# A change to a kernel

A Trainium2 kernel in raw Bass. Each change is traced through the code before it is run; then its result is given, and at the end why.

## The inputs

From the reference program:

~~~python
kernel_name = 'mk_gnn_ffn_d2_gnn_r32_024f51'
~~~

The reference program's inputs, by name, type and shape:

~~~text
x: float32 [3125, 256]
src: int32 [50000]
dst: int32 [50000]
edge_attr_32: float32 [50000, 32]
L0_gnn_We0: float32 [32, 64]
L0_gnn_be0: float32 [64]
L0_gnn_We1: float32 [32, 64]
L0_gnn_be1: float32 [64]
L0_gnn_Wo0: float32 [256]
L0_gnn_bo0: float32 []
L0_gnn_Wo1: float32 [256]
L0_gnn_bo1: float32 []
L0_gnn_Wg0: float32 [256, 256]
L0_gnn_as0: float32 [4, 64]
L0_gnn_ad0: float32 [4, 64]
L0_gnn_Wge0: float32 [64, 256]
L0_gnn_ae0: float32 [4, 64]
L0_gnn_bg0: float32 [256]
L0_gnn_Wg1: float32 [256, 256]
L0_gnn_as1: float32 [1, 256]
L0_gnn_ad1: float32 [1, 256]
L0_gnn_Wge1: float32 [64, 256]
L0_gnn_ae1: float32 [1, 256]
L0_gnn_bg1: float32 [256]
L0_ffn_gate_w: float32 [256, 8]
L0_ffn_gate_b: float32 [8]
L0_ffn_w1: float32 [8, 256, 1024]
L0_ffn_b1: float32 [8, 1024]
L0_ffn_w2: float32 [8, 1024, 256]
L0_ffn_b2: float32 [8, 256]
L1_gnn_lin_w: float32 [1, 256]
L1_gnn_lin_b: float32 [1]
L1_ffn_W_fx: float32 [256, 512]
L1_ffn_b_fx: float32 [512]
L1_ffn_W_x: float32 [256, 512]
L1_ffn_b_x: float32 [512]
L1_ffn_W_slice: float32 [64, 64]
L1_ffn_b_slice: float32 [64]
L1_ffn_W_q: float32 [64, 64]
L1_ffn_W_k: float32 [64, 64]
L1_ffn_W_v: float32 [64, 64]
L1_ffn_W_out: float32 [512, 256]
L1_ffn_b_out: float32 [256]
L1_ffn_temperature: float32 [1, 8, 1, 1]
~~~

## The kernel

This version passes the check below. Parts that the changes do not touch are left out, as marked.

~~~python
from contextlib import ExitStack
import concourse.bass as bass
from concourse import mybir
P = 128
N, E, D = 3125, 50000, 256
NB = -(-N // P)
NP = NB * P
RING = 14
ET = -(-(-(-E // P)) // RING) * RING
EP = ET * P
SPLIT = 9
ED, PH = 32, 64
# ... lines 13 to 25 left out
def after(count):
    return count + 1
class Linked:
    def __init__(self, eng, sem, base=0):
        self.eng, self.sem, self.base, self.n = eng, sem, base, 0
    def __call__(self, instruction):
        self.n += 1
        instruction.then_inc(self.sem, 1)
        self.eng.wait_ge(self.sem, after(self.base + self.n))
class Space:
# ... lines 36 to 45 left out
        for sem in self.sems:
            self.nc.gpsimd.sem_inc(sem, 1)
    def sb(self, name, shape, dt=F32):
        return self.ctx.enter_context(self.nc.sbuf_tensor(f"{self.tag}_{name}", shape, dt))
    def ps(self, name, shape=(P, 512), dt=F32):
        return self.ctx.enter_context(self.nc.psum_tensor(f"{self.tag}_{name}", list(shape), dt))
    def sem(self, name):
        self.sems.append(self.nc.alloc_semaphore(f"{self.tag}_{name}"))
        return self.sems[-1]
# ... lines 55 to 57 left out
def at(ap, i):
    s = ap[:, bass.ds(i, 1)] if len(ap.shape) == 2 else ap[:, bass.ds(i, 1), :]
    return s if len(ap.shape) == 2 else s.rearrange("p a f -> p (a f)")
# ... lines 61 to 95 left out
def graph_tables(nc, g, io):
    with ExitStack() as ctx:
# ... lines 98 to 109 left out
        loaded, linked, hot, used = s.sem("loaded"), s.sem("linked"), s.sem("hot"), s.sem("used")
# ... lines 111 to 121 left out
        with s.block() as block:
# ... lines 123 to 134 left out
            def _(dve):
# ... lines 136 to 152 left out
                def group(n, half):
                    dve.wait_ge(used, after(n))
# ... lines 155 to 157 left out
                    nc.vector.tensor_tensor(
# ... lines 159 to 161 left out
                        ALU.is_equal).then_inc(hot, 1)
# ... lines 163 to 195 left out
            def _(pe):
                pe.wait_ge(hot, after(1))
                nc.tensor.matmul(hist[:, 0:NB], zero16[:, :], oh_high[:, 0, :], start=True, stop=False,
                                 skip_group_check=True)
                def group(n, half):
                    pe.wait_ge(hot, after(n + 1))
# ... lines 202 to 204 left out
                    mm.then_inc(used, 1)
# ... lines 206 to 219 left out
def load_rows(eng, x, rows, came):
    for c, sem in enumerate(came):
        part = slice(c * ROWS_PART, (c + 1) * ROWS_PART)
        eng.dma_start(x[:, part, :], rows.rearrange("(b p) d -> p b d", p=P)[:, part, :]).then_inc(sem, 16)
def rows_sems(s):
    return [s.sem(f"rows{c}") for c in range(NB // ROWS_PART)]
class Norm:
# ... lines 227 to 231 left out
    def on_vector(self, dve, sem, x, came=()):
# ... lines 233 to 237 left out
        link = Linked(dve, sem, NB)
        for b in range(NB):
            last = dve.bn_aggr(self.pair[:, b, :], self.stats[:, b, :])
# ... lines 241 to 256 left out
def lagged(eng, step, ahead=1):
# ... lines 258 to 266 left out
def project_nodes(nc, g, io, layer, x_in, normalise):
    H = HEADS[layer]
    F = D // H
    W = D + 2 * H + 1
    with ExitStack() as ctx:
# ... lines 272 to 282 left out
        sums = s.sb("sums", [P, NB, 2 * H + 1])
# ... lines 284 to 287 left out
        wts, linked, link2, wready = (s.sem(n) for n in ("wts", "linked", "link2", "wready"))
# ... lines 289 to 293 left out
        with s.block() as block:
            @block.sync
            def _(sp):
# ... lines 297 to 302 left out
                def body(blocks):
                    for b, i, j in blocks:
                        sp.wait_ge(m_read[i], after(j + 1))
                        sp.dma_start(g.hx_rows[bass.ds(b * P, P), :], full[i][:, :]).then_inc(stored[i], 16)
# ... lines 307 to 313 left out
            def _(dve):
# ... lines 315 to 327 left out
                def feed(b, i, j):
# ... lines 329 to 332 left out
                    else:
                        dve.tensor_copy(xs[i][:, :], at(x, b)).then_inc(fed[i], 1)
                def step(block, following):
                    if following:
                        feed(*following)
                    b, i, j = block
                    dve.wait_ge(m_done[i], after(j + 1))
                    dve.wait_ge(stored[i], after(16 * j))
                    dve.tensor_copy(row[i][:, :, 0:F], prod_ps[i][:, 0:D].rearrange("p (h f) -> p h f", h=H))
                    dve.tensor_copy(at(sums, b), prod_ps[i][:, D:W]).then_inc(m_read[i], 1)
# ... lines 343 to 352 left out
                dve.tensor_copy(g.node_d[:, :, 0:H], sums[:, :, H:2 * H]).then_inc(summed, 1)
            @block.scalar
            def _(act):
                if normalise:
                    norm.on_scalar(act)
                def body(blocks):
                    for b, i, j in blocks:
# ... lines 360 to 363 left out
                        if normalise:
                            act.wait_ge(fed[i], after(j + 1))
                            act.dma_start(g.x_norm[bass.ds(b * P, P), :], xs[i][:, :]).then_inc(kept[i], 16)
                pairs(act, body)
                act.wait_ge(summed, after(1))
                act.activation(g.small_sb[:, :, 4], sums[:, :, 2 * H], ACT.Exp, bias=bo[:, 0:1]).then_inc(tabled, 1)
            @block.tensor
            def _(pe):
# ... lines 372 to 378 left out
                def step(block, following):
                    if following:
                        turn(*following)
                    b, i, j = block
                    pe.wait_ge(t_copied[i], after(j + 1))
                    pe.wait_ge(m_read[i], after(j))
                    for k in range(2):
                        mm = pe.matmul(prod_ps[i][:, 0:W], xt[i][:, k, :], w[:, k, :], start=(k == 0), stop=(k == 1))
                    mm.then_inc(m_done[i], 1)
                turn(0, 0, 0)
                lagged(pe, step)
def edge_terms(s, g, io, banks):
# ... lines 391 to 398 left out
    room, used = g.counts[:, :, :].rearrange("p b n -> p (b n)").bitcast(F32), [0]
    def part(width, rows=P):
# ... lines 401 to 407 left out
    wts, linked, ready, stored = (s.sem(n) for n in ("e_wts", "e_linked", "e_ready", "e_stored"))
# ... lines 409 to 411 left out
    def on_sync(sp):
        for n in range(2):
# ... lines 414 to 418 left out
            sp.dma_start(ae[lo:hi, :], io[f"L0_gnn_ae{n}"].rearrange("h f -> (h f)").rearrange(
                "(a n) -> a n", a=1).to_broadcast([PH, D])).then_inc(wts, 16)
# ... lines 421 to 426 left out
    def on_vector(dve):
        link = Linked(dve, linked)
# ... lines 429 to 435 left out
        dve.sem_inc(ready, 1)
# ... lines 437 to 448 left out
    def on_scalar(act):
        for r in range(ROUNDS):
# ... lines 451 to 453 left out
            act.activation(hid[0][r % 2], up[0][:, 0:WIDE], ACT.Relu, bias=be[:, 0:1]).then_inc(act_hid, 1)
            act.activation(hid[1][r % 2], up[1][:, 0:WIDE], ACT.Relu, bias=be[:, 0:1]).then_inc(act_hid, 1)
    def on_tensor(pe):
        pe.wait_ge(ready, after(1))
# ... lines 458 to 482 left out
def lookup(nc, g, layer):
    H = HEADS[layer]
# ... lines 485 to 487 left out
    CHUNK = 28
# ... lines 489 to 492 left out
    with ExitStack() as ctx:
        s = Space(nc, ctx, f"look{layer}")
        room, used = g.counts[:, SPLIT:, :].rearrange("p b n -> p (b n)"), [0]
# ... lines 496 to 499 left out
        hot = [part(CHUNK * P) for i in range(2)]
# ... lines 501 to 507 left out
        numbered, linked, tabled, masked, hotted, looked, multed, picked = (
            s.sem(n) for n in ("numbered", "linked", "tabled", "masked", "hotted", "looked", "multed", "picked"))
# ... lines 510 to 512 left out
        with s.block() as block:
# ... lines 514 to 522 left out
            def _(pool):
                pool.iota(lane[:, :], pattern=[[0, 1]], base=0, channel_multiplier=1,
                          allow_small_or_imprecise_dtypes=True).then_inc(numbered, 1)
                pool.memset(g.per_edge[:, :, :], 0.0).then_inc(numbered, 1)
            @block.vector
            def _(dve):
# ... lines 529 to 534 left out
                dve.tensor_tensor(pieces[:, 2, :], flat(rest), pieces[:, 1, :], ALU.subtract).then_inc(tabled, 1)
                dve.wait_ge(numbered, after(2))
                def spread(c):
# ... lines 538 to 540 left out
                    dve.tensor_scalar(hot[c % 2], low[c % 3], lane[:, 0:1], None, ALU.is_equal).then_inc(hotted, 1)
                    rows = slice(c * CHUNK, (c + 1) * CHUNK)
                    dve.tensor_tensor(mask[:, rows, :], g.count[:, 0:NB].unsqueeze(1).to_broadcast([P, CHUNK, NB]),
                                      high[:, rows].unsqueeze(2).to_broadcast([P, CHUNK, NB]),
                                      ALU.is_equal).then_inc(masked, 1)
# ... lines 546 to 586 left out
def counts_part(nc, g, io, c_sems, blocks, first_part):
    lo, hi = blocks
    with ExitStack() as ctx:
# ... lines 590 to 597 left out
        number = s.sb("number", [P, NP], F16)
# ... lines 599 to 603 left out
        numbered, linked, ready, diag = (s.sem(n) for n in ("numbered", "linked", "ready", "diag"))
        hot, used, summed, act_read, dve_read = c_sems
        edges = edge_terms(s, g, io, acc) if first_part else None
        with s.block() as block:
# ... lines 608 to 612 left out
            def _(pool):
                pool.iota(number[:, :], pattern=[[1, NP]], base=-HALF, channel_multiplier=0,
                          allow_small_or_imprecise_dtypes=True).then_inc(numbered, 1)
            def bounds(eng, b):
                return (eng.value_load(g.tiles[0:1, bass.ds(b, 1)], min_val=0, max_val=ET - 1),
                        eng.value_load(g.tiles[0:1, bass.ds(b + 1, 1)], min_val=0, max_val=ET - 1))
            @block.vector
            def _(dve):
# ... lines 621 to 626 left out
                dve.sem_inc(ready, 1)
                dve.wait_ge(numbered, after(1))
# ... lines 629 to 631 left out
                def step(t, b):
                    dve.wait_ge(used, after(t + b))
                    dve.tensor_scalar(at(oh_dst, (t + b) % DEPTH), count16[:, :], at(g.dst_f, t), at(g.minus_base, b),
                                      ALU.subtract, ALU.is_equal)
                    dve.tensor_scalar(at(oh_src, (t + b) % DEPTH), number[:, :], at(src_f, t), None,
                                      ALU.is_equal).then_inc(hot, 1)
                def block_sums(b, more):
                    first, last = bounds(dve, b)
# ... lines 640 to 671 left out
            def _(pe):
                if edges:
                    edges["tensor"](pe)
                    pe.sem_inc(used, DEPTH - 1)
                pe.wait_ge(ready, after(1))
                with pe.Fori(lo, hi) as b:
                    first, last = bounds(pe, b)
# ... lines 679 to 685 left out
                    with pe.Fori(first, last + 1) as t:
                        pe.wait_ge(hot, after(t + b + 1))
# ... lines 688 to 691 left out
                        mm.then_inc(used, 1)
# ... lines 693 to 696 left out
def edge_weights(nc, g, io, layer):
    H = HEADS[layer]
    first_head = sum(HEADS[:layer])
    chunks = [(c, min(P, ET - c)) for c in range(0, ET, P)]
    with ExitStack() as ctx:
# ... lines 702 to 705 left out
        before, here, tail = dsts[:, 0:ET], dsts[:, ET:], dsts[:, :].bitcast(F32)
        same, fresh = s.sb("same", [P, ET]), s.sb("fresh", [P, ET])
        rows = s.sb("rows", [P, 4, 2 * H])
# ... lines 709 to 715 left out
        loaded, linked = s.sem("loaded"), s.sem("linked")
# ... lines 717 to 719 left out
        weighed, exp_done, w_stored, turned_cols, copied_cols = (
            s.sem(n) for n in ("weighed", "exp_done", "w_stored", "turned_cols", "copied_cols"))
# ... lines 722 to 726 left out
        with s.block() as block:
# ... lines 728 to 744 left out
            def _(pool):
                pool.wait_ge(stored, after(16))
                for b in range(NB):
                    pool.indirect_dma_start(
                        out=ends[:, b, :], out_offset=None, in_=g.edge_scan,
                        in_offset=bass.IndirectOffsetOnAxis(ap=g.seg_end[:, b:b + 1], axis=0)).then_inc(gathered, 16)
# ... lines 751 to 756 left out
            def _(dve):
# ... lines 758 to 779 left out
                link(dve.tensor_tensor(same[:, :], before, here, ALU.is_equal))
                link(dve.tensor_scalar(fresh[:, :], same[:, :], -1.0, BIG, ALU.add, ALU.mult))
                link(dve.memset(rows[:, :, :], 0.0))
                link(dve.tensor_reduce(rows[:, 2, 0:1], same[:, :], AX, ALU.min))
                link(dve.tensor_copy(rows[:, 2, 1:2 * H], rows[:, 2, 0:1].to_broadcast([P, 2 * H - 1])))
                link(dve.tensor_scalar(rows[:, 3, :], rows[:, 2, :], -1.0, BIG, ALU.add, ALU.mult))
                link(dve.tensor_tensor(uh, uh, pe_all[:, :, 4:5].rearrange("p j a -> p a j").to_broadcast([P, H, ET]),
# ... lines 787 to 791 left out
                link(dve.tensor_copy(rows[:, 0, 0:H], pe_all[:, ET - 1, 0:H]))
                link(dve.tensor_copy(rows[:, 1, 0:H], pe_all[:, ET - 1, H:2 * H]))
# ... lines 794 to 806 left out
                link(dve.tensor_tensor(top[:, :, :], top[:, :, :], ends[:, :, 0:1].to_broadcast([P, NB, H]), ALU.add))
# ... lines 808 to 814 left out
                link(dve.tensor_tensor(self_v[:, :, :], self_v[:, :, :], fill[:, :, H:2 * H], ALU.subtract))
                dve.sem_inc(weighed, 1)
                dve.wait_ge(spread, after(16))
                for c in range(2 * H):
                    scan_sum(uh[:, 0, :], pe_all[:, :, c], 0.0)
                    link(dve.tensor_copy(rows[:, 0, c:c + 1], uh[:, 0, ET - 1:ET]))
# ... lines 821 to 825 left out
                link(dve.tensor_tensor(uh, uh, pe_all[:, :, H:2 * H].rearrange("p j h -> p h j"), ALU.subtract))
                dve.sem_inc(weighed, 1)
                for i, (c, n) in enumerate(chunks):
                    for h in range(H):
                        k = i * H + h
                        dve.wait_ge(turned_cols, after(k + 1))
                        dve.tensor_copy(g.w_cols[:, c:c + n, h], cols_ps[k % 2][:, 0:n]).then_inc(copied_cols, 1)
            @block.scalar
            def _(act):
                act.wait_ge(weighed, after(1))
                act.activation(g.w_self[:, :, 0:H], self_v[:, :, :], ACT.Exp).then_inc(exp_done, 1)
                act.wait_ge(weighed, after(2))
                act.activation(v[:, :].rearrange("p (j h) -> p h j", h=H), uh, ACT.Exp).then_inc(exp_done, 1)
            @block.tensor
            def _(pe):
                for n in range(2):
                    pe.wait_ge(summed_up, after(n + 1))
                    for k in range(4):
                        mm = pe.transpose(turn_ps[0:2 * H, k * P:(k + 1) * P], rows[:, k, :], g.ident[:, :])
                    mm.then_inc(transposed, 1)
                    pe.wait_ge(chained, after(n + 1))
                    for k in range(2):
                        mm = pe.transpose(back_ps[:, k * 2 * H:(k + 1) * 2 * H], chain[:, k, 0:P],
                                          g.ident[0:2 * H, 0:2 * H])
                    mm.then_inc(returned, 1)
                for i, (c, n) in enumerate(chunks):
                    pe.wait_ge(w_loaded[i], after(16))
                    for h in range(H):
                        k = i * H + h
                        if k >= 2:
                            pe.wait_ge(copied_cols, after(k - 1))
                        pe.transpose(cols_ps[k % 2][:, 0:n], by_tile[i][:, h:P * H:H],
                                     g.ident[0:n, 0:n]).then_inc(turned_cols, 1)
def aggregate(nc, g, io, layer, out_dram):
    H = HEADS[layer]
    F = D // H
    R = H * (F + 1)
    with ExitStack() as ctx:
# ... lines 864 to 872 stand in the diff
        zero = s.sb("zero", [P, P])
        acc, idle = s.ps("acc", (P, 2, 512)), s.ps("idle")
        yh = y[:, :].rearrange("p (h f) -> p h f", h=H)
        came = [s.pool_sem(f"came{k}") for k in range(RING)]
# ... lines 877 to 887 stand in the diff
        with s.block() as block:
            @block.gpsimd
            def _(pool):
                with pool.Fori(0, ET // (2 * RING)) as j:
                    for i in range(2):
                        pool.tensor_copy(now[i][:, :], g.src_i[:, bass.ds((2 * j + i) * RING, RING)]).then_inc(picked, 1)
                        pool.wait_ge(picked, after(2 * j + i + 1))
                        pool.sem_inc(gate, 1)
                        for q in range(RING // 2):
                            pool.wait_ge(freed, after((2 * j + i) * (RING // 2) + q + 1))
                            pool.sem_inc(gate, 1)
                            for k in (2 * q, 2 * q + 1):
                                pool.indirect_dma_start(
                                    out=ring[:, k, :], out_offset=None, in_=g.hx_rows,
                                    in_offset=bass.IndirectOffsetOnAxis(ap=now[i][:, k:k + 1], axis=0)
                                ).then_inc(came[k], 16)
            @block.sync
            def _(sp):
                with sp.Fori(0, ET // RING) as j:
                    for k in range(RING):
                        sp.wait_ge(came[k], 16 * (j + 1))
                        sp.sem_inc(in_order, 1)
            @block.scalar
            def _(act):
                act.dma_start(bias[:, :], across(io[f"L0_gnn_bg{layer}"], D)).then_inc(consts, 16)
                def load(b):
                    act.dma_start(own[:, :], g.hx_rows[bass.ds(b * P, P), :]).then_inc(loaded, 16)
                    for n, src in enumerate(residuals):
                        act.dma_start(res[:, n, :], src[bass.ds(b * P, P), :]).then_inc(loaded, 16)
# ... lines 917 to 952 stand in the diff
                dve.memset(zero[:, :], 0.0).then_inc(linked, 1)
# ... lines 954 to 980 stand in the diff
                    for n in range(1, len(residuals)):
                        link(dve.tensor_tensor(base, base, res[:, n, :], ALU.add))
                    dve.wait_ge(summed, after(b + 1))
                    dve.wait_ge(stored, after(16 * b))
                    for h in range(H):
                        cols = slice(h * (F + 1), (h + 1) * (F + 1))
                        looped = dve.scalar_tensor_tensor(
                            yh[:, h, :], own[:, cols], g.w_self[:, bass.ds(b, 1), h:h + 1].rearrange("p a f -> p (a f)"),
                            acc[:, bass.ds(b % 2, 1), cols].rearrange("p a f -> p (a f)"), ALU.mult, ALU.add)
                    link(looped)
                    dve.sem_inc(read, 1)
                    link(dve.reciprocal(inv[:, :], yh[:, :, F]))
                    if layer:
                        link(dve.scalar_tensor_tensor(y[:, 0:D], y[:, 0:D], inv[:, 0:1], base, ALU.mult, ALU.add))
                    else:
                        link(dve.tensor_tensor(own[:, 0:D].rearrange("p (h f) -> p h f", h=H), yh[:, :, 0:F],
                                               inv[:, :].unsqueeze(2).to_broadcast([P, H, F]), ALU.mult))
# ... lines 998 to 1011 stand in the diff
                    pe.wait_ge(read, after(b))
# ... lines 1013 to 1022 stand in the diff
                        for _ in range(12):
                            pe.matmul(idle[:, 0:P], zero[:, :], zero[:, :], start=True, stop=True)
                        with pe.Fori(first + 1, last + 1) as p:
                            step(p)
                    pe.matmul(sums[:, 0:1], zero[:, :], zero[:, 0:1], start=False, stop=True,
                              skip_group_check=True).then_inc(summed, 1)
def route(nc, g, io):
    with ExitStack() as ctx:
        s = Space(nc, ctx, "rte")
        x = s.sb("x", [P, NB, D])
        gw, gb = s.sb("gw", [P, 2, NE]), s.sb("gb", [P, NE])
        xs = [s.sb(f"xs{i}", [P, D]) for i in range(2)]
        xt = [s.sb(f"xt{i}", [P, 2, P]) for i in range(2)]
        cube = lambda n: s.sb(n, [P, NB, NE])
        logits, hot, number, work, before = (cube(n) for n in ("logits", "hot", "number", "work", "before"))
        top, choice, place, kept_f = (s.sb(n, [P, NB]) for n in ("top", "choice", "place", "kept_f"))
        zero = s.sb("zero", [P, NB])
        norm = Norm(s)
        turned = [s.ps(f"turned{i}") for i in range(2)]
        lg = [s.ps(f"lg{i}") for i in range(2)]
        sums = s.ps("sums")
        loaded, linked, link2, numbered, shifted, expd, hotted, cumulated, placed = (
            s.sem(n) for n in ("loaded", "linked", "link2", "numbered", "shifted", "expd", "hotted", "cumulated",
                               "placed"))
# ... lines 1047 to 1050 left out
        with s.block() as block:
# ... lines 1052 to 1057 left out
            def _(pool):
                pool.iota(number[:, :, :], pattern=[[0, NB], [1, NE]], base=0, channel_multiplier=0,
                          allow_small_or_imprecise_dtypes=True).then_inc(numbered, 1)
                pool.wait_ge(placed, after(1))
                for b in range(NB):
                    pool.indirect_dma_start(
                        out=g.expert_in, out_offset=bass.IndirectOffsetOnAxis(ap=g.slot_in[:, b:b + 1], axis=0),
# ... lines 1065 to 1067 left out
            def _(dve):
                norm.on_vector(dve, linked, x, rows_came)
                dve.wait_ge(loaded, after(32))
                link = Linked(dve, link2)
# ... lines 1072 to 1075 left out
                def step(block, following):
                    if following:
                        feed(*following)
                    b, i, j = block
                    dve.wait_ge(m_done[i], after(j + 1))
                    dve.tensor_tensor(at(logits, b), lg[i][:, 0:NE], gb[:, :], ALU.add).then_inc(m_read[i], 1)
                feed(0, 0, 0)
                feed(1, 1, 0)
                lagged(dve, step, ahead=2)
                wide = lambda t: t[:, :].unsqueeze(2).to_broadcast([P, NB, NE])
                dve.wait_ge(m_read[0], after(-(-NB // 2)))
                dve.wait_ge(m_read[1], after(NB // 2))
                dve.wait_ge(numbered, after(1))
                link(dve.tensor_reduce(top[:, :], logits[:, :, :], AX, ALU.max))
                link(dve.tensor_tensor(work[:, :, :], logits[:, :, :], wide(top), ALU.subtract))
                dve.sem_inc(shifted, 1)
                link(dve.tensor_tensor(hot[:, :, :], logits[:, :, :], wide(top), ALU.is_lt))
                link(dve.scalar_tensor_tensor(hot[:, :, :], hot[:, :, :], float(NE), number[:, :, :], ALU.mult, ALU.add))
                link(dve.tensor_reduce(choice[:, :], hot[:, :, :], AX, ALU.min))
                link(dve.tensor_tensor(hot[:, :, :], number[:, :, :], wide(choice), ALU.is_equal))
# ... lines 1096 to 1101 left out
                link(dve.tensor_copy(flat(work), sums[:, 256:256 + W]))
# ... lines 1103 to 1105 left out
                link(dve.tensor_tensor(before[:, :, :], before[:, :, :], work[:, :, :], ALU.subtract))
                link(dve.tensor_tensor(flat(before), flat(before), sums[:, 0:W], ALU.add))
# ... lines 1108 to 1122 left out
            def _(act):
                norm.on_scalar(act)
                def body(blocks):
# ... lines 1126 to 1130 left out
                    for b, i, j in blocks:
                        act.activation(at(x, b), xs[i][:, :], ACT.Copy).then_inc(kept[i], 1)
# ... lines 1133 to 1136 left out
            def _(pe):
# ... lines 1138 to 1144 left out
                def step(block, following):
                    if following:
                        turn(*following)
                    b, i, j = block
                    pe.wait_ge(t_copied[i], after(j + 1))
                    pe.wait_ge(m_read[i], after(j))
                    for k in range(2):
                        mm = pe.matmul(lg[i][:, 0:NE], xt[i][:, k, :], gw[:, k, :], start=(k == 0), stop=(k == 1))
                    mm.then_inc(m_done[i], 1)
# ... lines 1154 to 1158 left out
                pe.matmul(sums[:, 256:256 + W], g.ones[:, :], flat(hot), start=True, stop=True).then_inc(cumulated, 1)
def experts(nc, g, io):
    KF = FF // P
    Q = SLOTS // P
    with ExitStack() as ctx:
# ... lines 1164 to 1167 left out
        rows = s.sb("rows", [P, Q, D])
# ... lines 1169 to 1189 left out
        with s.block() as block:
            @block.sync
            def _(sp):
                sp.dma_start(b1[:, :, :], io["L0_ffn_b1"].rearrange("e (p c) -> p e c", p=P)).then_inc(b_in, 16)
                sp.wait_ge(b_in, after(16))
                def body(e, i, j):
                    sp.wait_ge(t_done, after(2 * Q * e))
                    sp.dma_start(rows[:, :, :], one(in_d, e)).then_inc(rows_in, 16)
# ... lines 1198 to 1202 left out
                    sp.dma_start(b2[:, :], b2_d[bass.ds(e, 1), :].to_broadcast([P, D])).then_inc(b_in, 16)
# ... lines 1204 to 1220 left out
            def _(act):
                act.wait_ge(b_in, after(16))
                with act.Fori(0, NE) as e:
# ... lines 1224 to 1227 left out
                    for c in range(KF):
# ... lines 1229 to 1233 left out
                        act.activation(hid[c % 2][:, :], up[c % 2][:, :], ACT.Relu,
                                       bias=b1[:, bass.ds(e, 1), c:c + 1].rearrange("p a f -> p (a f)")).then_inc(act_done, 1)
            @block.tensor
            def _(pe):
                pe.sem_inc(u_done, KF)
                def body(e, i, j):
                    pe.wait_ge(rows_in, after(16 * (e + 1)))
                    pe.wait_ge(t_copied, after(2 * e))
                    for k in range(2):
                        for q in range(Q):
                            pe.transpose(turned[k][:, q * P:(q + 1) * P], rows[:, q, k:D:2], g.ident[:, :]).then_inc(t_done, 1)
                    def first(c):
# ... lines 1246 to 1264 left out
def combine(nc, g, io):
# ... lines 1266 to 1268 left out
    with ExitStack() as ctx:
# ... lines 1270 to 1273 left out
        loaded, stored, linked, done, shared, zeroed = (
            s.sem(n) for n in ("loaded", "stored", "linked", "done", "shared", "zeroed"))
        came_by = [s.pool_sem(f"came{c}") for c in range(parts)]
        view = lambda d, c: d.rearrange("(b p) d -> p b d", p=P)[:, c * PART:(c + 1) * PART, :]
        with s.block() as block:
# ... lines 1279 to 1305 left out
            def _(act):
                for c in range(parts):
                    act.wait_ge(came_by[c], 16 * PART)
                    for b in range(PART):
                        col = c * PART + b
                        act.activation(y[c % 2][:, b, :], y[c % 2][:, b, :], ACT.Copy,
                                       scale=g.share[:, col:col + 1]).then_inc(shared, 1)
# ... lines 1313 to 1330 left out
class Gate:
    def __init__(self, s):
        self.w, self.bias, self.junk = s.sb("w", [P, D]), s.sb("bias", [P, 1]), s.sb("junk", [P, D])
# ... lines 1334 to 1336 left out
        self.given, self.linked = s.sem("given"), s.sem("linked")
        self.dotted, self.gated, self.split, self.added = (
            [s.sem(f"{n}{i}") for i in range(2)] for n in ("dotted", "gated", "split", "added"))
    def load(self, sp, io):
        sp.dma_start(self.w[:, :], across(io["L1_gnn_lin_w"].rearrange("a n -> (a n)"), D)).then_inc(self.given, 16)
        sp.dma_start(self.bias[:, :], across(io["L1_gnn_lin_b"], 1)).then_inc(self.given, 16)
    LINKS = 5
    def on_vector(self, dve, link, i, turn, dis, acc_out, acc_in, came=None):
# ... lines 1345 to 1351 left out
        dve.tensor_tensor(low, self.rest[:, :], mid, ALU.subtract).then_inc(self.split[i], 1)
# ... lines 1353 to 1357 left out
    def on_scalar(self, act, i, turn):
        act.wait_ge(self.dotted[i], after(turn + 1))
        act.activation(self.gate[:, i:i + 1], self.dot[:, i:i + 1], ACT.Sigmoid,
                       bias=self.bias[:, 0:1]).then_inc(self.gated[i], 1)
# ... lines 1362 to 1364 left out
def hops_start(nc, g, io):
    with ExitStack() as ctx:
# ... lines 1367 to 1372 left out
        with s.block() as block:
            @block.sync
            def _(sp):
                load_rows(sp, x, g.x_moe, rows_came)
                gate.load(sp, io)
                def body(blocks):
                    for b, i, j in blocks:
                        sp.wait_ge(gate.split[i], after(j + 1))
# ... lines 1381 to 1383 left out
                        sp.dma_start(g.x_gcn[bass.ds(b * P, P), :], acc[i][:, :]).then_inc(saved[i], 16)
# ... lines 1385 to 1405 left out
def hops(nc, g, io):
    CHUNK = 5
    with ExitStack() as ctx:
# ... lines 1409 to 1418 left out
        with s.block() as block:
            @block.gpsimd
            def _(pool):
                def load(k, c):
                    pool.dma_start(hs[:, c * CHUNK:(c + 1) * CHUNK, :],
                                   g.hop_parts[bass.ds((k % 2) * NP + c * CHUNK * P, CHUNK * P), :].rearrange(
                                       "(b p) d -> p b d", p=P)).then_inc(here[c], 16)
                for c in range(NB // CHUNK):
                    load(0, c)
                with pool.Fori(0, HOPS - 1) as k:
                    for c in range(NB // CHUNK):
                        last = (c + 1) * CHUNK
                        products = (read_last[c], k + 1) if last < NB else (summed[0], TURNS[0] * (k + 1))
                        for done, count in (products, (kept[0], 16 * (TURNS[0] * k + (last + 1) // 2)),
                                            (kept[1], 16 * (TURNS[1] * k + last // 2))):
                            pool.wait_ge(done, after(count))
# ... lines 1435 to 1437 left out
            def _(sp):
                gate.load(sp, io)
                with sp.Fori(0, HOPS) as k:
                    def body(blocks):
                        for b, i, j in blocks:
                            turn = k * TURNS[i] + j
                            sp.wait_ge(saved[i], after(16 * turn))
                            sp.dma_start(acc[i][:, :], g.x_gcn[bass.ds(b * P, P), :]).then_inc(came[i], 16)
                        for b, i, j in blocks:
                            turn = k * TURNS[i] + j
                            sp.wait_ge(gate.split[i], after(turn + 1))
# ... lines 1449 to 1451 left out
                            sp.dma_start(g.x_gcn[bass.ds(b * P, P), :], acc[i][:, :]).then_inc(saved[i], 16)
# ... lines 1453 to 1481 left out
            def _(pe):
                with pe.Fori(0, HOPS) as k:
                    def body(blocks):
                        for b, i, j in blocks:
                            pe.wait_ge(read[i], after(k * TURNS[i] + j))
                            for t in range(NB):
                                if t % CHUNK == 0:
                                    pe.wait_ge(here[t // CHUNK], 16 * (k + 1))
                                count = g.counts[:, t, bass.ds(b * P, P)]
# ... lines 1491 to 1497 left out
def slice_weights(nc, g, a, io):
    HW = SH * SD
    with ExitStack() as ctx:
# ... lines 1501 to 1508 left out
        loaded, linked, turned, copied, ready, folded = (
            s.sem(n) for n in ("loaded", "linked", "turned", "copied", "ready", "folded"))
        nm = lambda n: io[f"L1_ffn_{n}"]
        with s.block() as block:
# ... lines 1513 to 1523 left out
            def _(pool):
                pool.iota(a.valid[:, :], pattern=[[P, NB]], base=0, channel_multiplier=1,
                          allow_small_or_imprecise_dtypes=True).then_inc(ready, 1)
            @block.vector
            def _(dve):
                link = Linked(dve, linked)
                dve.wait_ge(loaded, after(16 * 7))
                dve.wait_ge(ready, after(1))
# ... lines 1532 to 1535 left out
                dve.sem_inc(ready, 1)
# ... lines 1537 to 1553 left out
            def _(pe):
# ... lines 1555 to 1559 left out
                pe.wait_ge(ready, after(2))
# ... lines 1561 to 1570 left out
def slice_tokens(nc, g, a, io):
    HW = SH * SG
    with ExitStack() as ctx:
# ... lines 1574 to 1583 left out
        bn, linked, summed, zeroed = s.sem("bn"), s.sem("linked"), s.sem("summed"), s.sem("zeroed")
# ... lines 1585 to 1590 left out
        with s.block() as block:
            @block.vector
            def _(dve):
# ... lines 1594 to 1601 left out
                def step(block, following):
                    b, i, j = block
                    link = Linked(dve, linked, 6 * b)
                    w = heads(sw[i][:, :])
                    dve.wait_ge(m_done[i], after(j + 1))
                    link(dve.tensor_tensor(sw[i][:, :], lg[i][:, :], a.bias[:, :], ALU.add))
                    dve.sem_inc(m_read[i], 1)
                    link(dve.tensor_reduce(peak[:, :], w, AX, ALU.max))
                    link(dve.tensor_tensor(w, w, wide(peak), ALU.subtract))
                    dve.sem_inc(shifted[i], 1)
                    if following:
                        feed(*following)
                    dve.wait_ge(expd[i], after(j + 1))
                    link(dve.tensor_reduce(total[:, :], w, AX, ALU.add))
                    link(dve.reciprocal(total[:, :], total[:, :]))
                    link(dve.tensor_tensor(w, w, wide(total), ALU.mult))
                    dve.sem_inc(soft[i], 1)
# ... lines 1619 to 1624 left out
            def _(act):
# ... lines 1626 to 1631 left out
                def step(block, following):
                    b, i, j = block
                    act.wait_ge(shifted[i], after(j + 1))
                    act.activation(sw[i][:, :], sw[i][:, :], ACT.Exp).then_inc(expd[i], 1)
                    if following:
                        turn_copy(*following)
                    act.wait_ge(f_done, after(b + 1))
                    act.activation(at(a.swt, b), flipped[:, :], ACT.Copy).then_inc(f_copied, 1)
# ... lines 1640 to 1642 left out
            def _(pe):
# ... lines 1644 to 1658 left out
                def step(block, following):
                    b, i, j = block
                    if following:
                        logits(*following)
                    pe.wait_ge(soft[i], after(j + 1))
                    pe.wait_ge(f_copied, after(b))
                    for m in range(4):
                        mm = pe.transpose(flipped[:, m * P:(m + 1) * P], sw[i][:, m * P:(m + 1) * P], g.ident[:, :])
                    mm.then_inc(f_done, 1)
                    for m in range(4):
                        mm = pe.matmul(tok[m][:, 0:D + 1], sw[i][:, m * P:(m + 1) * P], xs[i][:, :], start=False,
                                       stop=False, skip_group_check=True)
                    mm.then_inc(tok_done[i], 1)
# ... lines 1672 to 1676 left out
def slice_attention(nc, g, a, io):
    with ExitStack() as ctx:
# ... lines 1679 to 1689 left out
        loaded, linked, vec, ten, expd = (s.sem(n) for n in ("loaded", "linked", "vec", "ten", "expd"))
# ... lines 1691 to 1782 left out
def slice_output(nc, g, a, io, out):
    with ExitStack() as ctx:
# ... lines 1785 to 1787 left out
        bias = s.sb("bias", [P, D])
        acc = [s.ps(f"acc{i}") for i in range(2)]
        loaded, linked = s.sem("loaded"), s.sem("linked")
# ... lines 1791 to 1831 left out
def main_program(nc, io, out):
    with ExitStack() as whole:
# ... lines 1834 to 1843 left out
        g.ident, g.count, g.ones = g.sb("ident", [P, P]), g.sb("count", [P, P]), g.sb("ones", [P, P])
# ... lines 1845 to 1848 left out
        with ExitStack() as counted:
            g.counts = counted.enter_context(nc.sbuf_tensor("counts", [P, NB, NP], F16))
            with ExitStack() as graph:
# ... lines 1852 to 1861 left out
                c_sems = [c_space.sem(n) for n in ("hot", "used", "summed", "act_read", "dve_read")]
                c_space.arm()
                for layer, target in enumerate((g.x_mid, g.x_gnn)):
                    if layer:
                        project_nodes(nc, g, io, layer, g.x_mid, False)
                    with ExitStack() as held:
                        words = max(ET * (SW + 1), ET * SW + 2 * NB * SW, RING * ROW)
                        room = held.enter_context(nc.sbuf_tensor(f"room{layer}", [P, words], F32))
# ... lines 1870 to 1874 left out
                        g.w_cols = held.enter_context(nc.sbuf_tensor(f"w_cols{layer}", [P, ET, 4], F32))
# ... lines 1876 to 1915 left out
~~~

## The check

Each version is built for the chip and then run in the instruction-level simulator with its race detector on. The run must end, and the outputs must be finite and agree with the reference within bounds. A version can fail by a data race, a semaphore race, a deadlock, NaN or inf, wrong values, a read of memory that it has not written, or a refusal by the build. The simulator fills memory that was never written with NaN and refuses most reads of bytes that still belong to an earlier tile. The race detector takes semaphore waits and drains, with what follows from them, as order. Queue order serves between TensorE's matmuls and transposes, except in the row-tile case below; on another engine it does not order a compute instruction's write after an earlier compute instruction's read, whatever the distance. It also counts as data races, when nothing orders them, two engines on one PSUM bank and 32-partition quadrant, reads included; two matmuls from different row tiles of one tiling mode into one bank and quadrant; and two Pool instructions in which different Q7 cores both read or both write the same 16 partitions, the cores being counted from each operand's start partition. A wait on an engine's compute instruction covers its earlier compute instructions. Most reads of SBUF or PSUM bytes last written under another tensor's name are refused, padding included.

## Change 1, to the kernel above

~~~diff
--- before.py
+++ after.py
@@ -864,9 +864,9 @@
         s = Space(nc, ctx, f"agg{layer}")
         ring = g.ring
         now = [s.sb(f"now{i}", [P, RING], I32) for i in range(2)]
-        oh, far = ([s.sb(f"{n}{k}", [P, P]) for k in range(2)] for n in ("oh", "far"))
-        nodes = s.sb("nodes", [P, P])
-        msg = s.sb("msg", [P, 4, R])
+        oh = [s.sb(f"oh{k}", [P, P]) for k in range(2)]
+        nodes = s.sb("nodes", [P, 2, P])
+        msg = None if layer else s.sb("msg", [P, 4, R])
         own, res = s.sb("own", [P, ROW]), s.sb("res", [P, 3, D])
         y, inv = s.sb("y", [P, R]), s.sb("inv", [P, H])
         bias = s.sb("bias", [P, D])
@@ -877,11 +877,10 @@
         picked, gate, in_order, freed, summed, read, loaded, finished, stored, consts, linked = (
             s.sem(n) for n in ("picked", "gate", "in_order", "freed", "summed", "read", "loaded", "finished", "stored",
                                "consts", "linked"))
-        weighed, apart, numbered = s.sem("weighed"), s.sem("apart"), s.sem("numbered")
-        hot, used = ([s.sem(f"{n}{k}") for k in range(2)] for n in ("hot", "used"))
+        ready, used = ([s.sem(f"{n}{k}") for k in range(2)] for n in ("ready", "used"))
         residuals = [g.x_norm] if layer == 0 else [g.x_mid, g.x_norm, io["x"]]
         n_loads = 1 + len(residuals)
-        n_links = len(residuals) + (3 if layer else 5)
+        n_links = len(residuals) + (4 if layer else 6)
         def bounds(eng, b):
             return (eng.value_load(g.tile_pairs[0:1, bass.ds(b, 1)], min_val=0, max_val=ET // 2 - 1),
                     eng.value_load(g.tile_pairs[0:1, bass.ds(b + 1, 1)], min_val=0, max_val=ET // 2 - 1))
@@ -917,36 +916,11 @@
                 def store(b):
                     act.wait_ge(finished, after(b + 1))
                     act.dma_start(out_dram[bass.ds(b * P, P), :], y[:, 0:D]).then_inc(stored, 16)
-                def step(p, b):
-                    for k in range(2):
-                        act.wait_ge(hot[k], after(p + b))
-                        act.activation(far[k][:, :], nodes[:, :], ACT.Abs, bias=at(g.dst_f, 2 * p + k)).then_inc(apart, 1)
-                    for k in range(2):
-                        act.wait_ge(apart, after(2 * (p + b) + k + 1))
-                        act.wait_ge(used[k], after(p + b + 1))
-                        act.activation(oh[k][:, :], far[k][:, :], ACT.Relu, scale=-1.0,
-                                       bias=g.ones[:, 0:1]).then_inc(hot[k], 1)
-                def number(b):
-                    act.activation(nodes[:, :], g.count[:, :], ACT.Identity, scale=-1.0,
-                                   bias=at(g.minus_base, b)).then_inc(numbered, 1)
-                    act.wait_ge(numbered, after(b + 1))
-                def rest_of_block(b, more):
-                    first, last = bounds(act, b)
-                    with act.If(last > first):
-                        with act.Fori(first + 1, last + 1) as p:
-                            step(p, b)
-                    if more:
-                        number(b + 1)
-                        step(last, b + 1)
+                load(0)
+                with act.Fori(0, NB - 1) as b:
                     store(b)
-                    if more:
-                        load(b + 1)
-                load(0)
-                number(0)
-                step(0, 0)
-                with act.Fori(0, NB - 1) as b:
-                    rest_of_block(b, True)
-                rest_of_block(NB - 1, False)
+                    load(b + 1)
+                store(NB - 1)
                 act.wait_ge(stored, after(16 * NB))
             @block.vector
             def _(dve):
@@ -954,27 +928,36 @@
                 dve.sem_inc(freed, RING // 2)
                 dve.sem_inc(read, 1)
                 dve.wait_ge(consts, after(16))
-                def step(p, b):
+                def step(p, b, frees=False):
                     dve.wait_ge(in_order, after(2 * p + 2))
-                    dve.wait_ge(used[1], after(p + b))
-                    split = lambda t: t.rearrange("p k (h f) -> p (k h) f", h=H)
-                    weighted = dve.tensor_tensor(
-                        split(msg[:, bass.ds((p + b) % 2 * 2, 2), :]),
-                        split(ring[:, bass.ds(p % (RING // 2) * 2, 2), 0:R]),
-                        g.w_cols[:, bass.ds(2 * p, 2), 0:H].rearrange("p k h -> p (k h)").unsqueeze(2)
-                        .to_broadcast([P, 2 * H, F + 1]) if H == 4 else
-                        g.w_cols[:, bass.ds(2 * p, 2), 0:1].to_broadcast([P, 2, F + 1]), ALU.mult)
-                    weighted.then_inc(weighed, 1)
+                    if not layer:
+                        split = lambda t: t.rearrange("p k (h f) -> p (k h) f", h=H)
+                        weighted = dve.tensor_tensor(
+                            split(msg[:, bass.ds((p + b) % 2 * 2, 2), :]),
+                            split(ring[:, bass.ds(p % (RING // 2) * 2, 2), 0:R]),
+                            g.w_cols[:, bass.ds(2 * p, 2), 0:H].rearrange("p k h -> p (k h)").unsqueeze(2)
+                            .to_broadcast([P, 2 * H, F + 1]), ALU.mult)
+                        if frees:
+                            weighted.then_inc(freed, 1)
+                    for k in range(2):
+                        dve.wait_ge(used[k], after(p + b))
+                        if layer:
+                            if frees and k == 1:
+                                dve.sem_inc(freed, 1)
+                            hot = dve.tensor_scalar(oh[k][:, :], at(nodes, b % 2), at(g.dst_f, 2 * p + k),
+                                                    at(g.w_cols, 2 * p + k)[:, 0:1], ALU.is_equal, ALU.mult)
+                        else:
+                            hot = dve.tensor_scalar(oh[k][:, :], at(nodes, b % 2), at(g.dst_f, 2 * p + k), None, ALU.is_equal)
+                        hot.then_inc(ready[k], 1)
                 def sum_block(b, more):
                     first, last = bounds(dve, b)
                     with dve.If(last > first):
                         with dve.Fori(first + 1, last + 1) as p:
-                            dve.wait_ge(weighed, after(p + b))
-                            dve.sem_inc(freed, 1)
-                            step(p, b)
+                            step(p, b, True)
+                    link = Linked(dve, linked, 2 + n_links * b)
                     if more:
+                        link(dve.tensor_scalar(at(nodes, (b + 1) % 2), g.count[:, :], at(g.minus_base, b + 1), None, ALU.subtract))
                         step(last, b + 1)
-                    link = Linked(dve, linked, 1 + n_links * b)
                     dve.wait_ge(loaded, after(16 * n_loads * (b + 1)))
                     base = res[:, 0, :]
                     link(dve.tensor_tensor(base, base, bias[:, :], ALU.add))
@@ -998,14 +981,14 @@
                         link(dve.tensor_tensor(y[:, 0:D], own[:, 0:D], base, ALU.add))
                         link(dve.tensor_scalar(y[:, 0:D], y[:, 0:D], 0.0, None, ALU.max))
                     dve.sem_inc(finished, 1)
+                dve.tensor_scalar(nodes[:, 0, :], g.count[:, :], g.minus_base[:, 0:1], None, ALU.subtract).then_inc(linked, 1)
+                dve.wait_ge(linked, after(2))
                 step(0, 0)
                 with dve.Fori(0, NB - 1) as b:
                     sum_block(b, True)
                 sum_block(NB - 1, False)
             @block.tensor
             def _(pe):
-                for k in range(2):
-                    pe.sem_inc(used[k], 1)
                 pe.wait_ge(linked, after(1))
                 with pe.Fori(0, NB) as b:
                     first, last = bounds(pe, b)
@@ -1013,10 +996,10 @@
                     sums = at(acc, b % 2)
                     pe.matmul(sums[:, 0:1], zero[:, :], zero[:, 0:1], start=True, stop=False, skip_group_check=True)
                     def step(p):
-                        pe.wait_ge(weighed, after(p + b + 1))
                         for k in range(2):
-                            pe.wait_ge(hot[k], after(p + b + 1))
-                            pe.matmul(sums[:, 0:R], oh[k][:, :], at(msg, (p + b) % 2 * 2 + k), start=False, stop=False,
+                            pe.wait_ge(ready[k], after(p + b + 1))
+                            rows = at(ring, p % (RING // 2) * 2 + k)[:, 0:R] if layer else at(msg, (p + b) % 2 * 2 + k)
+                            pe.matmul(sums[:, 0:R], oh[k][:, :], rows, start=False, stop=False,
                                       skip_group_check=True).then_inc(used[k], 1)
                     step(first)
                     with pe.If(last > first):
~~~

### Trace

1. Hunks in the diff's order.
- Buffers: `far` goes, `nodes` becomes `[P, 2, P]`, and `msg` exists only for layer 0.
- Semaphores: `weighed`, `apart`, `numbered` and `hot` go, `ready` comes, and `n_links` grows by one.
- ScalarE: the one-hot arithmetic goes; `load` and `store` stay.
- VectorE: `step` builds `oh[k]` and, in layer 1, scales it by `g.w_cols`. It also signals `freed` differently. `sum_block` renumbers `nodes` under `link`, whose base is now 2, and `nodes` slot 0 is written before `step(0, 0)`.
- TensorE: the first increments of `used` go. Matmuls wait on `ready[k]` and in layer 1 read `ring` directly.

2. Are the values the same? The old path gave nodes = -count + minus_base, far = |nodes + dst_f| and oh = relu(1 - far). That is 1 where dst_f = count - minus_base. The new `nodes` is `g.count` minus `minus_base`, compared by `ALU.is_equal` with `dst_f`. For integer labels this is the same one-hot. In layer 1 the weight is per edge, which is the partition of `oh[k]`, the stationary operand. So oh.T @ ring equals the old onehot.T @ (w*ring) up to rounding. The columns are still `0:R`, with R = 257 for one head, inside one bank.

3. Are the new operands legal? `at(nodes, b % 2)` on a 3-D tensor gives `[P, P]`. `at(g.w_cols, 2 * p + k)[:, 0:1]` gives `[P, 1]` in F32. The Trainium skill (DVE scalar operands) says two pointer scalars must share a dtype. The allocation of `dst_f` is left out, but it serves in `counts_part` as a pointer scalar beside `minus_base`, and the old code passed both as an activation bias. Float32 fits both uses. The matmul takes `oh` in float32 and `ring`, a view of the F32 `room`. Both are in SBUF and the types match. Each tensor_scalar has one tensor input, so the rule about two inputs in different quadrants does not apply.

4. Is `oh[k]`, a single buffer per k, protected? Let n = p + b. VectorE waits `used[k]` at `after(n)`. With the two `pe.sem_inc(used[k], 1)` gone, this means n real matmuls, those of steps 0 to n-1. At n = 0 it passes at once. At n = 1 it needs matmul 0, which waits for `ready[k]` at `after(1)`, given by step 0. At a middle n = 60 it needs matmul 59. The write of `oh[k]` follows its last reader exactly.

5. `msg` is written before the `used` wait of its own step, so is its slot free? Step n writes slot n % 2, last read by the matmuls of step n-2. Step n-1 on the same queue already waited for both `used[k]` at `after(n - 1)`, which covers matmuls 0 to n-2. For n = 2 that is the wait at n = 1, covering matmul 0. The write has a semaphore order behind it. The read side: TensorE waits `ready[k]`, incremented by a tensor_scalar issued after `weighted`; a wait on an engine's compute instruction covers its earlier compute instructions.

6. Ring release, layer 0. The pool needs `freed` real 7m + q + 1, of which 7 come from the start. Pair 7, in slot 0, needs 8, so one release. It comes from `weighted` of p = 1, whose completion covers the read of pair 0. The extra `step(last, b + 1)` reads pair `last` without a release, and step last + 1 releases it later. After step p the count is 7 + p, as with the old `sem_inc`, so the final total also stays.

7. Ring release, layer 1. The reader is now TensorE. The `sem_inc(freed, 1)` stands after both waits: `used[0]` at k = 0 and `used[1]` at k = 1, each at `after(n)`. So both matmuls of step n-1, which read pair p-1, are finished, and so is any earlier block's read of that pair. The chain matmul, `used`, VectorE, `freed`, pool DMA is complete. For arrival, VectorE waits `in_order` at `after(2 * p + 2)` before the tensor_scalar that raises `ready[k]`, so the gathered rows have landed before TensorE reads them.

8. Could the release arrive too late and deadlock? For pair p the pool needs p - 6 releases, and VectorE has given p - 1 before it waits for pair p. That leaves a margin of five. Block ends: after the steps of block b, VectorE does `step(last, b + 1)`, needing only matmuls of block b. Block b on TensorE is gated by `read` at `after(b)`, with one increment given at the start, so by the read of block b-2. At b = 2 that is block 0, read in `sum_block(0)`, and `step(last, 2)` comes only in `sum_block(1)`. VectorE then waits `summed`, which needs only block b. No cycle forms.

9. `nodes` slots: queue order on VectorE does not place a write after an earlier read. In `sum_block(b)` slot (b+1)%2 is overwritten; its last readers are the tensor_scalars of block b-1's last step n'. The first step of block b is n'+1, since `first` of b equals `last` of b-1. It waited `used[k]` at `after(n' + 1)`. Matmul n' had waited for `ready[k]` of those very readers. So used, matmul and ready order the write. For block 1 (b = 0) slot 1 has no earlier reader. For block 24 slot 0 is written at b = 23, last read by block 22. The read after the write is held by `link`, and for slot 0 at the start by `dve.wait_ge(linked, after(2))`.

10. Linked counts. Before the loop there are two increments, the memset and the first `nodes`. Layer 0 then has nodes, bias, looped, reciprocal, scale, add and max: seven = 1 + 6. Layer 1 has nodes, bias, two residuals, looped, reciprocal and final: seven = 3 + 4. Block 0 starts at 2, block 1 at 9, block 24 at 170. The last block skips `nodes`, but `Linked` counts calls, so its waits still match. TensorE's `linked` wait at `after(1)` is met first by the memset, since VectorE finishes in order and its increments climb from one engine.

11. Waits removed with the ScalarE block: its `apart`, `numbered`, `hot` and `used` waits guarded only `far`, `nodes` and `oh`, which it no longer touches. `store(b)` waits `finished` before `load(b + 1)` rewrites `own` and `res`, and VectorE raises `finished` after its last linked op. `store(NB - 1)` closes the run. `y` is held by `stored` at `after(16 * b)`.

12. PSUM: `acc` keeps one bank per parity. VectorE reads bank b%2 after `summed`, and TensorE returns to it only after `read`. The new VectorE work touches SBUF only. Space falls by 512 bytes per partition in `far`/`nodes`, and by all of `msg` in layer 1. No remaining line reads `msg`, `weighed` or `hot` in layer 1.

13. Weighing: no fault was found. The riskiest new access is TensorE reading `ring` in layer 1 while the pool refills it. It is closed by `dve.wait_ge(used[k], after(p + b))` standing before `dve.sem_inc(freed, 1)` at k = 1. What remains is the unseen dtype of `dst_f` and the builder's handling of register expressions such as `p % (RING // 2)` on TensorE. The forecast is that the version passes.

Verdict before the run: it passes the check (chance of passing: 87 in 100).

### Result

The version passed the check. It also gave the right result on a Trainium2 chip.

## Why change 1 passed

A near version failed with a data race:

~~~text
RaceCondition: Single-core race (core 0)
WRITE(agg0_nodes) without proper synchronization with prior op READ(agg0_nodes) which is DVE instruction #1064, but this WRITE is only synchronized with DVE instructions through #1061.
Prior Instruction I-4746 : DVE TensorScalarPtr out=[dt.float32@agg0_oh1_set:[[128, 128], [1, 128]]] in=[dt.float32@agg0_nodes_set:[[128, 128], [1, 128]], dt.float32@dst_f_set:R[DVE_tmp_4751][[392, 128], [1, 1]]] op0=AluOpType.is_equal reverse0=False op1=AluOpType.bypass reverse1=False apply_transpose=False is_tensor_scalar_addr=False is_scalar_tensor_tensor=False is_tensor_tensor_scan=False negate_second_output=False  update:S[agg0_ready1]++1
[cut]
~~~

From that version to this one:

~~~diff
--- before.py
+++ after.py
@@ -866,5 +866,5 @@
         now = [s.sb(f"now{i}", [P, RING], I32) for i in range(2)]
         oh = [s.sb(f"oh{k}", [P, P]) for k in range(2)]
-        nodes = s.sb("nodes", [P, P])
+        nodes = s.sb("nodes", [P, 2, P])
         msg = None if layer else s.sb("msg", [P, 4, R])
         own, res = s.sb("own", [P, ROW]), s.sb("res", [P, 3, D])
@@ -945,8 +945,8 @@
                             if frees and k == 1:
                                 dve.sem_inc(freed, 1)
-                            hot = dve.tensor_scalar(oh[k][:, :], nodes[:, :], at(g.dst_f, 2 * p + k),
+                            hot = dve.tensor_scalar(oh[k][:, :], at(nodes, b % 2), at(g.dst_f, 2 * p + k),
                                                     at(g.w_cols, 2 * p + k)[:, 0:1], ALU.is_equal, ALU.mult)
                         else:
-                            hot = dve.tensor_scalar(oh[k][:, :], nodes[:, :], at(g.dst_f, 2 * p + k), None, ALU.is_equal)
+                            hot = dve.tensor_scalar(oh[k][:, :], at(nodes, b % 2), at(g.dst_f, 2 * p + k), None, ALU.is_equal)
                         hot.then_inc(ready[k], 1)
                 def sum_block(b, more):
@@ -957,5 +957,5 @@
                     link = Linked(dve, linked, 2 + n_links * b)
                     if more:
-                        link(dve.tensor_scalar(nodes[:, :], g.count[:, :], at(g.minus_base, b + 1), None, ALU.subtract))
+                        link(dve.tensor_scalar(at(nodes, (b + 1) % 2), g.count[:, :], at(g.minus_base, b + 1), None, ALU.subtract))
                         step(last, b + 1)
                     dve.wait_ge(loaded, after(16 * n_loads * (b + 1)))
@@ -982,5 +982,5 @@
                         link(dve.tensor_scalar(y[:, 0:D], y[:, 0:D], 0.0, None, ALU.max))
                     dve.sem_inc(finished, 1)
-                dve.tensor_scalar(nodes[:, :], g.count[:, :], at(g.minus_base, 0), None, ALU.subtract).then_inc(linked, 1)
+                dve.tensor_scalar(nodes[:, 0, :], g.count[:, :], g.minus_base[:, 0:1], None, ALU.subtract).then_inc(linked, 1)
                 dve.wait_ge(linked, after(2))
                 step(0, 0)
~~~

The easiest place to break is the renumbering of `nodes` in `sum_block`, issued on VectorE just after the block's last comparisons. The near version had one buffer. Its message names a write to `agg0_nodes` unordered with the read that builds `oh1` and increments `agg0_ready1`. That read is #1064, and the write is ordered only through #1061. The write is likely `link(dve.tensor_scalar(nodes[:, :], ...` in `sum_block`, because no wait lies between it and the last `step`.

Here `at(nodes, (b + 1) % 2)` writes the slot that block b-1 read. Let that block's last step be number n'. The first step of block b is n'+1, and its `dve.wait_ge(used[k], after(p + b))` needs matmuls 0 to n'. Matmul n' waited for `ready[k]`, which those reads increment. So a chain of read, `ready`, matmul, `used` and VectorE stands before the write. The latest readers, those of block b, use the other slot.

The deciding rule is the check's: queue order on VectorE does not order a write after an earlier read. The message shows it applied.

In layer 1, ring reuse is held separately: both `used` waits precede `dve.sem_inc(freed, 1)`, so the matmuls that read pair p-1 are complete before its release.

The trace in hindsight. The forecast was right. Step 9 decided it: it asked what orders the `nodes` write after its last readers and closed the question with the `used` wait of block b's first step. Step 3 took the dtype of `dst_f` by inference; the message prints it as float32. Its "`ring`, a view of the F32 `room`" rested on a left-out line. The pass shows that the build accepted the operands and the `p % (RING // 2)` expression on TensorE, the doubts left open in step 13.

To carry over. When VectorE takes over rewriting a small table that its own earlier instructions read, find the semaphore wait that covers the last reader. If none exists for the current block, check that the write goes to the other slot and that a wait through the consumer covers that slot's last readers.
